# A change to a kernel

A Trainium2 kernel in raw Bass. Each change is traced through the code before it is run; then its result is given, and at the end why.

## The inputs

From the reference program:

~~~python
kernel_name = 'mk_macaron_d1_jaxref_r8_f244ec'
_drawn_inputs = setup_inputs
def setup_inputs(seed: int=0):
    np.random.seed(seed)
    _w = jnp.asarray
    def _L0_attn_setup():
        import jax, jax.numpy as jnp
        import numpy as np
        B, T, D, P, ALPHA, PR = (4, 512, 128, 64, 4, 64)
        key = jax.random.key(seed)
        ks = jax.random.split(key, 9)
        g = lambda k, shape, scale: jax.random.normal(k, shape, jnp.float32) * scale
        return {'x': jax.random.normal(ks[0], (B, T, D), jnp.float32), 'W_toP': g(ks[1], (D, P), D ** (-0.5)), 'W_U': g(ks[2], (D, P, ALPHA), D ** (-0.5)), 'W_F': g(ks[3], (D, P), D ** (-0.5)), 'W_V': g(ks[4], (P, ALPHA), 1.0), 'W_lam': g(ks[5], (P, PR), P ** (-0.5)), 'B_mat': g(ks[6], (P, PR), P ** (-0.5)), 'C_mat': g(ks[7], (PR, P), PR ** (-0.5)), 'W_fromP': g(ks[8], (P, D), P ** (-0.5))}
    _L0_attn_in = _L0_attn_setup()
    def _L0_ffn_setup():
        import jax, jax.numpy as jnp
        import numpy as np
        HIDDEN = 128
        NUM_EXPERTS = 8
        TOP_K = 2
        B, S = (2, 256)
        key = jax.random.key(seed)
        k1, k2, k3, k4, k5 = jax.random.split(key, 5)
        d, dff, E = (HIDDEN, 4 * HIDDEN, NUM_EXPERTS)
        x = jax.random.normal(k1, (B, S, d), dtype=jnp.float32)
        W1 = jax.random.normal(k2, (E, d, dff), dtype=jnp.float32) * (1.0 / np.sqrt(d))
        b1 = jax.random.normal(k3, (E, dff), dtype=jnp.float32) * 0.01
        W2 = jax.random.normal(k4, (E, dff, d), dtype=jnp.float32) * (1.0 / np.sqrt(dff))
        b2 = jax.random.normal(k5, (E, d), dtype=jnp.float32) * 0.01
        return {'x': x, 'W1': W1, 'b1': b1, 'W2': W2, 'b2': b2}
    _L0_ffn_in = _L0_ffn_setup()
    _d = {'L0_attn_x': _L0_attn_in['x'], 'L0_attn_W_toP': _L0_attn_in['W_toP'], 'L0_attn_W_U': _L0_attn_in['W_U'], 'L0_attn_W_F': _L0_attn_in['W_F'], 'L0_attn_W_V': _L0_attn_in['W_V'], 'L0_attn_W_lam': _L0_attn_in['W_lam'], 'L0_attn_B_mat': _L0_attn_in['B_mat'], 'L0_attn_C_mat': _L0_attn_in['C_mat'], 'L0_attn_W_fromP': _L0_attn_in['W_fromP'], 'L0_ffn_W1': _L0_ffn_in['W1'], 'L0_ffn_b1': _L0_ffn_in['b1'], 'L0_ffn_W2': _L0_ffn_in['W2'], 'L0_ffn_b2': _L0_ffn_in['b2']}
    _x0 = _d['L0_attn_x']
    _d['L0_attn_x'] = jax.random.normal(jax.random.fold_in(jax.random.key(seed), 1), (16, 512, 128), dtype=_x0.dtype)
    del _x0
    return _d
def setup_inputs(seed=0):
    import zlib
    import numpy as np
    out = dict(_drawn_inputs(seed))
    spreads = {}
    factors = {'L0_ffn_b1': 8.0, 'L0_ffn_b2': 8.0}
    for name, (base, spread) in spreads.items():
        noise = np.random.default_rng([zlib.crc32(name.encode()), seed]).standard_normal(out[name].shape)
        drawn = base * np.exp(spread * noise) if base else spread * noise
        out[name] = jnp.asarray(drawn.astype(out[name].dtype))
    for name, factor in factors.items():
        out[name] = (out[name] * factor).astype(out[name].dtype)
    return out
~~~

## The kernel

This version passes the check below. Parts that the changes do not touch are left out, as marked.

~~~python
from contextlib import ExitStack
import concourse.bass as bass
from concourse import mybir
F32, F16, I32 = mybir.dt.float32, mybir.dt.float16, mybir.dt.int32
ALU = mybir.AluOpType
ACT = mybir.ActivationFunctionType
AX = mybir.AxisListType
PE_E, ACT_E, DVE_E = mybir.EngineType.PE, mybir.EngineType.Activation, mybir.EngineType.DVE
P = 128
EPS = 1e-5
def macaron_kernel(nc, x, W_toP, W_U, W_F, W_V, W_lam, B_mat, C_mat, W_fromP, W1, b1, W2, b2, out):
    B, T, D = x.shape
    E, _, DFF = W1.shape
    R = W_lam.shape[1]
    NA = W_U.shape[2]
    N = B * T
    NT = N // P
    FT = 256
    SUB = FT // P
    NJ = N // FT + E - 1
    NB = NJ * SUB
    CH = DFF // P
    RW = D + 2
    SLOTS = 4
    AHEAD, BEHIND = 3, 2
    XC = 8
    NX = NT // XC
    NPAIR = B // 2
    BY_DVE = 5
    GRP = 16
    WS = CH * 2 * P
# ... lines 32 to 35 left out
    with ExitStack() as ctx:
        def sb(name, shape, dt=F32):
            return ctx.enter_context(nc.sbuf_tensor(name, shape, dt))
        def sem(name):
            return ctx.enter_context(nc.semaphore(name))
        rows = nc.dram_tensor("rows", [N + 1, RW], F32, kind="Internal").ap()
        x1d = nc.dram_tensor("x1d", [N, D], F32, kind="Internal").ap()
        rows_t = rows[1:N + 1, :].rearrange("(t p) d -> p t d", p=P)
        x1_t = x1d.rearrange("(t p) d -> p t d", p=P)
        ps = ctx.enter_context(nc.psum_tensor("ps", [P, 8, 512], F32))
        H = [ps[:, 2 * e:2 * e + 2, :].rearrange("p a (b n) -> p (a b) n", n=FT) for e in range(2)]
        Y = [ps[:, 4 + k, :].rearrange("p (s n) -> p s n", s=SUB) for k in range(2)]
        XTP = ps[:, 6, 0:FT]
        X = sb("X", [P, NT, RW])
        bn = sb("bn", [P, NT, 6])
# ... lines 51 to 59 left out
        fold1 = sb("fold1", [P, P])
        diag2 = sb("diag2", [P, P])
        minus16 = sb("minus16", [P, P], F16)
        b2r = sb("b2r", [P, E, D])
        b2t = sb("b2t", [P, E, D])
        onehot_b = sb("onehot_b", [P, NT // GRP, P, GRP], F16)
        onehot_a = sb("onehot_a", [P, NT // GRP, NB, GRP], F16)
        iota_rep = sb("iota_rep", [P, P, GRP], F16)
# ... lines 68 to 72 left out
        scl = scl_i[:].bitcast(F32)
        sbit = sb("sbit", [P, 3], I32)
        ident = sb("ident", [P, P])
# ... lines 76 to 104 left out
        tcmp = sb("tcmp", [P, NJ + 1, E])
        tcls = sb("tcls", [P, NJ + 1])
        tcl1 = sb("tcl1", [P, NJ + 1])
        tabf = sb("tabf", [P, 3, NJ + 1])
        tab_w = sb("tab_w", [P, NJ + 1, 2], I32)
        tab_b2 = sb("tab_b2", [P, NJ + 1], I32)
        l_a = sb("l_a", [P, NT])
# ... lines 112 to 117 left out
        G = [sb(f"G{k}", [P, SUB, RW]) for k in range(SLOTS)]
# ... lines 119 to 121 left out
        hhi = [[sb(f"hhi{k}{e}", [P, CH, FT], F16) for e in range(2)] for k in range(2)]
        hlo = [[sb(f"hlo{k}{e}", [P, CH, FT], F16) for e in range(2)] for k in range(2)]
        O = [sb(f"O{k}", [P, SUB, D]) for k in range(SLOTS)]
# ... lines 125 to 141 left out
        XN = [pool2[:, k * XC * D:(k + 1) * XC * D].rearrange("p (t d) -> p t d", d=D) for k in range(2)]
        NXT = 3
        pool3 = onehot_b[:].rearrange("p g n t -> p (g n t)").bitcast(F32)
        XT = [z.rearrange("p (h t) -> p h t", h=2) for z in (
            pool2[:, 2 * XC * D:3 * XC * D], pool2[:, 3 * XC * D:4 * XC * D], pool3[:, 0:XC * D])]
        FG = pool1[:, 0:T]
        UU, LAM, SS = ([pool1[:, (1 + 2 * i + k) * T:(2 + 2 * i + k) * T] for k in range(2)] for i in range(3))
        x_in = [sem(f"x_in{c}") for c in range(NX)]
        x1_in = [sem(f"x1_in{c}") for c in range(NX)]
        w_in = [sem(f"w_in{i}") for i in range(4)]
# ... lines 152 to 161 left out
        scale_ready = sem("scale_ready")
# ... lines 163 to 168 left out
        w_rest = sem("w_rest")
        w_lo = sem("w_lo")
        b2_sum = sem("b2_sum")
        b2_ready = sem("b2_ready")
        att_pool = sem("att_pool")
        att_t = sem("att_t")
        att_ts = sem("att_ts")
        att_m = sem("att_m")
# ... lines 177 to 191 left out
        table_ready = sem("table_ready")
# ... lines 193 to 197 left out
        h_ready = [sem(f"h_ready{e}") for e in range(2)]
        hi_done = [sem(f"hi_done{e}") for e in range(2)]
        lo_done = [sem(f"lo_done{e}") for e in range(2)]
        res_done = sem("res_done")
        y_ready = sem("y_ready")
        y_half = sem("y_half")
        o_ready = sem("o_ready")
        scat = [sem(f"scat{k}") for k in range(SLOTS)]
        mxn0 = sem("mxn0")
# ... lines 207 to 218 left out
        def of_slot(k):
            return (NJ - k + SLOTS - 1) // SLOTS
        class Tile:
            def __init__(self, r, j):
                self.r, self.j = r, j
                self.k, self.slot = j % 2, j % SLOTS
            def __add__(self, n):
                return Tile(self.r, self.j + n)
            def done(self):
                return self.r * NJ + self.j + 1
            def moved(self):
                return 16 * SUB * (self.r * of_slot(self.slot) + self.j // SLOTS + 1)
            def valid(self):
                return 0 <= self.j < NJ
        def table(engine, tab, width, top):
            def load(j):
                _, vals = nc.values_load_multi_w_load_instructions(
                    tab[0:1, j * width:(j + 1) * width], engines=[engine], min_val=0, max_val=top,
                    skip_runtime_bounds_check_because="the table is worked out from classes clamped to 0 .. E - 1")
                return vals
            return load
        tok_pool = (1, 3)
        def fused(v, link, out, tmp, in0, scalar, in1, op0, op1):
            if v is nc.vector:
                return v.scalar_tensor_tensor(out=out, in0=in0, scalar=scalar, in1=in1, op0=op0, op1=op1)
            link(v.tensor_scalar(tmp, in0, scalar, None, op0))
            return v.tensor_tensor(out, tmp, in1, op1)
# ... lines 246 to 264 left out
        def class_sum(v, link, t0, n):
            s = slice(t0, t0 + n)
            link(v.tensor_tensor(l_a[:, s], X[:, s, 0], X[:, s, 1], ALU.add))
            link(v.tensor_tensor(l_b[:, s], l_a[:, s], l_m[:, s], ALU.subtract))
            return v.tensor_tensor(cls_s[:, s], l_b[:, s], l_y[:, s], ALU.mult)
        def chain(eng, step_done):
            count = [0]
            def link(ins, tiles=None):
                count[0] += 1
                ins.then_inc(step_done, 1)
                if tiles:
                    tiles.pop(0)()
                eng.wait_ge(step_done, count[0])
            return link
        @block.sync
        def _(sp):
            for c in range(NX):
                sp.dma_start(X[:, c * XC:(c + 1) * XC, 0:D], x_t[:, c * XC:(c + 1) * XC, :]).then_inc(x_in[c], 16)
            sp.wait_ge(x_in[NX // 2], 16)
            sp.dma_start(w1r[:], W1.rearrange("e d f -> d e f")).then_inc(w_in[0], 16)
            sp.dma_start(w2r[:], W2.rearrange("e (c p) d -> p e c d", p=P)).then_inc(w_in[2], 16)
            sp.dma_start(b2r[:], b2.rearrange("e d -> (e d)")[None, :].to_broadcast([P, E * D]).rearrange(
                "p (e d) -> p e d", e=E)).then_inc(w_in[3], 16)
            sp.wait_ge(const_dve, 1)
            sp.dma_start(rows[0:1, :], zeros[0:1, 0:RW]).then_inc(zero_row, 16)
            sp.wait_ge(stats_ready, 1)
            for g in range(2):
                s = slice(g * NT // 2, (g + 1) * NT // 2)
                sp.dma_start(rows_t[:, s, :], X[:, s, :]).then_inc(rows_out[0], 16)
            sp.wait_ge(b1_lo, 1)
            for half, src in enumerate((b1h, b1l)):
                sp.dma_start(w1s[P - 1:P, :, half * DFF:(half + 1) * DFF], src[:]).then_inc(b1_in, 16)
            sp.wait_ge(rows_out[0], 32)
            for k in range(SLOTS):
                sp.wait_ge(scat[k], 16 * SUB * of_slot(k))
            for c in range(NX):
                sp.dma_start(X[:, c * XC:(c + 1) * XC, 0:D], x1_t[:, c * XC:(c + 1) * XC, :]).then_inc(x1_in[c], 16)
            for g in range(NPAIR // 2):
                sp.wait_ge(ln3_ready[g], 1)
                s = slice(2 * g * XC, 2 * (g + 1) * XC)
                sp.dma_start(rows_t[:, s, :], X[:, s, :]).then_inc(rows_out[1], 16)
            sp.wait_ge(rows_out[1], 16 * NPAIR // 2)
            for k in range(SLOTS):
                sp.wait_ge(scat[k], 2 * 16 * SUB * of_slot(k))
        @block.gpsimd
        def _(pool):
# ... lines 311 to 334 left out
            g.tensor_copy(wB[:, 0:R], wf[:]).then_inc(att_pool, 1)
            def exponent(col, bound):
                link(g.tensor_scalar(sbit[:, col], bound.bitcast(I32), 2.0 ** -23, 60.0, ALU.mult, ALU.max))
                link(g.tensor_scalar(sbit[:, col], sbit[:, col], -0.5, (156.0 + 254.0) / 2 - 0.25, ALU.mult, ALU.add))
            def power(col):
                return g.tensor_scalar(scl_i[:, col], sbit[:, col], 2.0 ** 23, None, ALU.mult)
            c1, c2, c3 = slice(0, 1), slice(1, 2), slice(2, 3)
            pool.wait_ge(sum_in, 1)
            link(g.tensor_scalar(sums[:, c2], sums[:, c2], 4.0, None, ALU.mult))
            link(g.tensor_scalar(sums[:, c1], sums[:, c1], 4.0 * D, None, ALU.mult))
            link(g.tensor_tensor(sums[:, c1], sums[:, c1], sums[:, c2], ALU.add))
            exponent(c1, sums[:, c1])
            power(c1).then_inc(scale_ready, 1)
            pool.wait_ge(b1_hi, 2)
            g.tensor_tensor(b1l[:], b1f[:], b1h[:], ALU.subtract).then_inc(b1_lo, 1)
            pool.wait_ge(sum_in, 2)
            exponent(c2, sums[:, c3])
            power(c2).then_inc(scale_ready, 1)
            link(g.tensor_tensor(sbit[:, c3], sbit[:, c1], sbit[:, c2], ALU.add))
            link(g.tensor_scalar(sbit[:, c3], sbit[:, c3], -1.0, 3.0 * 127.0 - 2.0, ALU.mult, ALU.add))
            power(c3).then_inc(scale_ready, 1)
            pool.wait_ge(w_in[3], 16)
            g.tensor_tensor(b2t[:, 0:E - 1, :], b2r[:, 0:E - 1, :], b2r[:, 1:E, :], ALU.add)
            g.tensor_tensor(b2t[:, E - 1, :], b2r[:, E - 1, :], b2r[:, 0, :], ALU.add).then_inc(b2_sum, 1)
            def middle():
                for g3 in range(NPAIR // 2 - 1):
                    pool.wait_ge(bn3_done, g3 + 1)
                    link(moments(g, link, 2 * g3 * XC, 2 * XC))
                    class_sum(g, link, 2 * g3 * XC, 2 * XC).then_inc(ln3_ready[g3], 1)
            for r in range(2):
                if r == 1:
                    middle()
                for k in range(tok_pool[r]):
                    pool.wait_ge(sel_a, sum(tok_pool[:r]) + k + 1)
                    g.tensor_tensor(onehot_a[:, k], onehot_a[:, k], tokid[:, None, k * GRP:(k + 1) * GRP].to_broadcast(
                        [P, NB, GRP]), ALU.mult).then_inc(tok_by[0], 1)
                dst = x1d if r == 0 else out.rearrange("b t d -> (b t) d")
                def gather(tile, idx):
                    for s in range(SUB):
                        nc.gpsimd.indirect_dma_start(
                            out=G[tile.slot][:, s, :], out_offset=None, in_=rows,
                            in_offset=bass.IndirectOffsetOnAxis(ap=idx[:, s:s + 1], axis=0)).then_inc(gath[tile.slot], 16)
                def scatter(tile, idx):
                    for s in range(SUB):
                        nc.gpsimd.indirect_dma_start(
                            out=dst, out_offset=bass.IndirectOffsetOnAxis(ap=idx[:, SUB + s:SUB + s + 1], axis=0),
                            in_=O[tile.slot][:, s, :], in_offset=None,
                            bounds_check=N - 1, oob_is_err=False).then_inc(scat[tile.slot], 16)
                pool.wait_ge(route_ready, 1 + r)
                pool.wait_ge(rows_out[r], 32 if r == 0 else 16 * (NPAIR // 2))
                pool.wait_ge(zero_row, 16)
                for m in range(AHEAD):
                    gather(Tile(r, m), places[:, m, :])
                pool.wait_ge(back_ready, 1 + r)
                for j in range(NJ + BEHIND):
                    tile, idx = Tile(r, j), places[:, j + AHEAD, :]
                    if j + AHEAD < NJ:
                        if j >= 1:
                            pool.wait_ge(res_done, (tile + -1).done())
                        gather(tile + AHEAD, idx)
                    if j >= BEHIND:
                        pool.wait_ge(o_ready, (tile + -BEHIND).done())
                        scatter(tile + -BEHIND, idx)
        @block.scalar
        def _(act):
            nc.scalar.dma_start(b1r[:], b1).then_inc(w_in[1], 16)
            nc.scalar.dma_start(wtop[:], W_toP).then_inc(a_in, 16)
            nc.scalar.dma_start(wu[:], W_U).then_inc(a_in, 16)
# ... lines 403 to 413 left out
            nc.scalar.activation(iota_rep[:], iota_f[:].rearrange("p (n a) -> p n a", a=1).to_broadcast([P, P, GRP]),
                                 ACT.Copy).then_inc(iota_ready, 1)
            act.wait_ge(att_t, 1)
            nc.scalar.activation(wtT[:], ps[0:R, 5, 0:P], ACT.Copy)
# ... lines 418 to 439 left out
            act.wait_ge(sum_pe, 2)
            nc.scalar.activation(sums[:, 2:3], ps[:, 6, 2:3], ACT.Copy).then_inc(sum_in, 1)
            def half_of(i, lo):
                e = i % E
                if i < E:
                    return w1s[0:P - 1, e, lo * DFF:(lo + 1) * DFF], ps[0:P - 1, 2 + i % 4, :]
                return w2s[:, e, :, lo * P:(lo + 1) * P], ps[:, 2 + i % 4, :].rearrange("p (c d) -> p c d", d=D)
            def w_high(i):
                act.wait_ge(w_full, i + 1)
                dst, src = half_of(i, 0)
                nc.scalar.activation(dst, src, ACT.Copy).then_inc(w_hi, 1)
            def w_low(i):
                act.wait_ge(w_rest, i + 1)
                dst, src = half_of(i, 1)
                nc.scalar.activation(dst, src, ACT.Copy).then_inc(w_lo, 1)
            w_high(0)
            for i in range(1, 2 * E):
                if i == E - 1:
                    act.wait_ge(scale_ready, 2)
                    nc.scalar.activation(diag2[:], ident[:], ACT.Identity, scale=scl[:, 1:2]).then_inc(diag_ready, 1)
                w_high(i)
                w_low(i - 1)
            w_low(2 * E - 1)
            act.wait_ge(b2_sum, 1)
            nc.scalar.activation(b2t[:], b2t[:], ACT.Copy, scale=0.25).then_inc(b2_ready, 1)
            def ffn(r):
                def high(tile, e):
                    act.wait_ge(h_ready[e], tile.done())
                    if tile.j >= 2:
                        act.wait_ge(y_ready, (tile + -2).done())
                    nc.scalar.activation(hhi[tile.k][e][:], H[e], ACT.Relu).then_inc(hi_done[e], 1)
                def x_high(tile):
                    act.wait_ge(xt_ready, tile.done())
                    if tile.j >= 2:
                        act.wait_ge(h_ready[1], (tile + -2).done())
                    nc.scalar.activation(xhi[tile.k][:], XTP, ACT.Copy).then_inc(xhi_ready, 1)
                def normalise(tile):
                    act.wait_ge(gath[tile.slot], tile.moved())
                    if tile.j >= 1:
                        act.wait_ge(xt_ready, (tile + -1).done())
                    for s in range(SUB):
                        g = G[tile.slot]
                        ins = nc.scalar.activation(xn[:, s, 0:D - 1], g[:, s, 0:D - 1], ACT.Identity,
                                                   bias=g[:, s, D:D + 1], scale=g[:, s, D + 1:D + 2])
                    ins.then_inc(xn_ready, 1)
                normalise(Tile(r, 0))
                x_high(Tile(r, 0))
                normalise(Tile(r, 1))
                for j in range(NJ):
                    tile = Tile(r, j)
                    high(tile, 0)
                    if j + 1 < NJ:
                        x_high(tile + 1)
                    if j + 2 < NJ:
                        normalise(tile + 2)
                    high(tile, 1)
            ffn(0)
            def evac(q):
                act.wait_ge(mxt, q + 1)
                if q >= NXT:
                    act.wait_ge(mout, 2 * (q - NXT + 1))
                nc.scalar.activation(XT[q % NXT][:], ps[:, 0:2, :], ACT.Copy).then_inc(mev, 1)
            def norm(q, h):
                act.wait_ge(ln2_ready[q // 2], 1)
                if q >= 2:
                    act.wait_ge(mxt, q - 1)
                for u in range(h * XC // 2 if q else BY_DVE, (h + 1) * XC // 2):
                    t = q * XC + u
                    ins = nc.scalar.activation(XN[q % 2][:, u, :], X[:, t, 0:D], ACT.Identity,
                                               bias=X[:, t, D:D + 1], scale=X[:, t, D + 1:D + 2])
                ins.then_inc(mxn, 1)
# ... lines 511 to 534 left out
        def _(pe):
# ... lines 536 to 544 left out
            def warm(n, bank=0):
                for _ in range(n):
                    nc.tensor.matmul(ps[:, bank, :], ones16[:], ones_row[:], start=True, stop=True)
            sort_warm = (30, 6, 6, 0)
            def w_times(i):
                e = i % E
                if i == 0:
                    pe.wait_ge(att_w, 1)
                    pe.wait_ge(diag_ready, 1)
                if i == E:
                    pe.wait_ge(diag_ready, 2)
                if i >= 4:
                    pe.wait_ge(w_lo, i - 3)
                src = w1r[:, e, :] if i < E else w2r[:, e].rearrange("p c d -> p (c d)")
                nc.tensor.matmul(ps[:, 2 + i % 4, :], (fold1 if i < E else diag2)[:], src, start=True, stop=False,
                                 skip_group_check=True).then_inc(w_full, 1)
            def w_less(i):
                e = i % E
                pe.wait_ge(w_hi, i + 1)
                k, src = (P - 1, w1s[0:P - 1, e, 0:DFF]) if i < E else (P, w2s[:, e, :, 0:P])
                nc.tensor.matmul(ps[:, 2 + i % 4, :], minus16[0:k, :], src, start=False, stop=True,
                                 skip_group_check=True).then_inc(w_rest, 1)
            def sort(r):
                pe.wait_ge(oh_ready, r + 1)
                o = oh[:].rearrange("p e t -> p (e t)")
                nc.tensor.matmul(ps[:, 0, :], upper16[:], o, start=True, stop=True)
                nc.tensor.matmul(ps[:, 1, :], ones16[:], o, start=True, stop=True).then_inc(rank_ready, 1)
                if r == 0:
                    pe.wait_ge(sq_done, 1)
                    nc.tensor.matmul(ps[:, 6, 0:2], ones[:], sq[:, 0:2], start=True, stop=True).then_inc(sum_pe, 1)
                    w_times(0)
                    w_times(1)
                    pe.wait_ge(sq_done, 2)
                    nc.tensor.matmul(ps[:, 6, 2:3], ones[:], sq[:, 2:3], start=True, stop=True,
                                     skip_group_check=True).then_inc(sum_pe, 1)
                    w_times(2)
                    w_less(0)
                    w_times(3)
                    w_less(1)
                    w_less(2)
                for t in range(NT):
                    g, u = t // GRP, t % GRP
                    if u == 0 and r == 0:
                        for i in range(4 + 2 * g, 6 + 2 * g):
                            w_times(i)
                            w_less(i - 1)
                    if u == 0 and r == 1:
                        warm(sort_warm[g], 4)
                    if u == 0:
                        pe.wait_ge(sel_b, r * (NT // GRP) + g + 1)
                        if g < tok_pool[r]:
                            pe.wait_ge(tok_by[0], sum(tok_pool[:r]) + g + 1)
                        else:
                            pe.wait_ge(tok_by[1], r * (NT // GRP) + g + 1 - sum(tok_pool[:r + 1]))
                    ins = nc.tensor.matmul(ps[:, 7, g * NB:(g + 1) * NB], onehot_b[:, g, :, u], onehot_a[:, g, :, u],
                                           start=(t == 0), stop=(t == NT - 1), skip_group_check=True)
                ins.then_inc(perm_ready, 1)
            def ffn(r):
                load, held = table(PE_E, tab_w[:].rearrange("p j e -> p (j e)"), 2, (E - 1) * WS), {}
                w1v = w1s[:].rearrange("p e f -> p (e f)")
                w2v = w2s[:].rearrange("p e c f -> p (e c f)")
                def layer1(tile, e):
                    pe.wait_ge(xlo_ready, tile.done())
                    if tile.j >= 1:
                        pe.wait_ge(lo_done[e], (tile + -1).done())
                    for c in range(CH):
                        hi = w1v[:, bass.ds(held[tile.j][e] + c * P, P)]
                        lo = w1v[:, bass.ds(held[tile.j][e] + DFF + c * P, P)]
                        o = H[e][:, c, :]
                        nc.tensor.matmul(o, hi, xhi[tile.k][:], start=True, stop=False)
                        nc.tensor.matmul(o, hi, xlo[tile.k][:], start=False, stop=False)
                        ins = nc.tensor.matmul(o, lo, xhi[tile.k][:], start=False, stop=True)
                    ins.then_inc(h_ready[e], 1)
                def layer2(tile, e):
                    pe.wait_ge(lo_done[e], tile.done())
                    if e == 0 and tile.j >= 2:
                        pe.wait_ge(o_ready, (tile + -2).done())
                    for c in range(CH):
                        w = w2v[:, bass.ds(held[tile.j][e] + c * 2 * P, 2 * P)]
                        wh = w2v[:, bass.ds(held[tile.j][e] + c * 2 * P, P)]
                        for s in range(SUB):
                            tok = slice(s * P, (s + 1) * P)
                            first = e == 0 and c == 0 and s == 0
                            nc.tensor.matmul(Y[tile.k][:, s, :], hhi[tile.k][e][:, c, tok], w,
                                             start=first, stop=False, skip_group_check=True)
                            ins = nc.tensor.matmul(Y[tile.k][:, s, 0:P], hlo[tile.k][e][:, c, tok], wh, start=False,
                                                   stop=(e == 1 and c == CH - 1), skip_group_check=True)
                    if e == 1:
                        ins.then_inc(y_ready, 1)
                def step(tile):
                    now, nxt, was = tile.valid(), (tile + 1).valid(), tile.j >= 1
                    early = tile.j == NJ - 1
                    if now:
                        layer1(tile, 0)
                    if nxt:
                        pe.wait_ge(xn_ready, (tile + 1).done())
                        if tile.j >= 0:
                            pe.wait_ge(xlo_ready, tile.done())
                        for s in range(SUB):
                            ins = nc.tensor.transpose(XTP[:, s * P:(s + 1) * P], xn[:, s, :], ident[:])
                        ins.then_inc(xt_ready, 1)
                    if tile.j == -1:
                        warm(5)
                    if early:
                        layer1(tile, 1)
                    if was:
                        layer2(tile + -1, 0)
                    if now and not early:
                        layer1(tile, 1)
                    if was:
                        layer2(tile + -1, 1)
                pe.wait_ge(table_ready, 1 + r)
                for j in range(-1, NJ + 1):
                    if 0 <= j < NJ:
                        held[j] = load(j)
                    step(Tile(r, j))
                    held.pop(j - 1, None)
            sort(0)
            for i in range(12, 2 * E):
                w_times(i)
                w_less(i - 1)
            w_less(2 * E - 1)
            pe.wait_ge(w_lo, 2 * E)
            pe.wait_ge(b1_in, 32)
            warm(8)
            ffn(0)
            def xpose(q):
                if q == 0:
                    pe.wait_ge(mxn0, 1)
                pe.wait_ge(mxn, 2 * q + 1)
                if q >= 1:
                    pe.wait_ge(mev, q)
                for u in range(XC):
                    ins = nc.tensor.transpose(ps[:, u // 4, (u % 4) * P:(u % 4 + 1) * P], XN[q % 2][:, u, :], ident[:])
                ins.then_inc(mxt, 1)
            def outp(q, h):
                pe.wait_ge(mscan, q + 1)
                if q >= 1:
                    pe.wait_ge(mx2, 2 * q - 1 + h)
                for u in range(4):
                    o = ps[:, 5 + h, u * P:(u + 1) * P]
                    nc.tensor.matmul(o, XT[q % NXT][:, h, u * P:(u + 1) * P], m1[:], start=True, stop=False)
                    ins = nc.tensor.matmul(o, SS[q % 2][:, u * P:(u + 1) * P], m2[h][:], start=False, stop=True)
                ins.then_inc(mout, 1)
# ... lines 689 to 716 left out
        def _(dve):
            v = nc.vector
            link = chain(dve, dve_step)
            def row_stats(c):
                for t in range(c * XC, (c + 1) * XC):
                    ins = v.bn_stats(bn[:, t, :], X[:, t, 0:D])
                return ins
# ... lines 724 to 754 left out
            def sort(r):
# ... lines 756 to 787 left out
                for g in range(NT // GRP):
# ... lines 789 to 797 left out
                    v.tensor_tensor(onehot_b[:, g], iota_rep[:], b_h[:, None, s].to_broadcast([P, P, GRP]),
                                    ALU.is_equal).then_inc(sel_b, 1)
                dve.wait_ge(perm_ready, r + 1)
                gp = ps[:, 7, 0:NT // GRP * NB].rearrange("p (g n) -> p g n", n=NB)
                link(v.scalar_tensor_tensor(out=gm[:], in0=gp, scalar=0.0, in1=goff[:].rearrange(
                    "p (g a) -> p g a", a=1).to_broadcast([P, NT // GRP, NB]), op0=ALU.is_gt, op1=ALU.mult))
                link(v.tensor_tensor(gm[:], gm[:], gp, ALU.add))
                link(v.tensor_reduce(g_f[:], gm[:].rearrange("p g n -> p n g"), AX.X, ALU.add))
                v.tensor_copy(places[:, 0:NJ, 0:SUB], g_f[:].rearrange("p (j s) -> p j s", s=SUB)).then_inc(route_ready, 1)
                link(v.tensor_scalar(s_f[:], g_f[:], 0.0, float(2 * N + 1), ALU.is_equal, ALU.mult))
                v.scalar_tensor_tensor(out=places[:, AHEAD + BEHIND:, SUB:2 * SUB], in0=g_f[:].rearrange("p (j s) -> p j s", s=SUB),
# ... lines 809 to 813 left out
                link(v.tensor_scalar(tcls[:], tcls[:], float(E - 1), None, ALU.min))
                link(v.tensor_scalar(tcl1[:], tcls[:], float(E - 1), -float(E), ALU.is_ge, ALU.mult))
                link(v.scalar_tensor_tensor(out=tcl1[:], in0=tcls[:], scalar=1.0, in1=tcl1[:], op0=ALU.add, op1=ALU.add))
                for col, (src, by) in enumerate(((tcls, WS), (tcl1, WS), (tcls, D))):
                    ins = v.tensor_scalar(tabf[:, col, :], src[:], float(by), None, ALU.mult)
                link(ins)
                v.tensor_copy(tab_w[:], tabf[:, 0:2, :].rearrange("p c j -> p j c"))
                v.tensor_copy(tab_b2[:], tabf[:, 2, :]).then_inc(table_ready, 1)
            sort(0)
            dve.wait_ge(b2_ready, 1)
            dve.wait_ge(scale_ready, 3)
            def ffn(r):
                load = table(DVE_E, tab_b2[:], 1, (E - 1) * D)
                b2v = b2t[:].rearrange("p e d -> p (e d)")
                def x_low(tile):
                    dve.wait_ge(xhi_ready, tile.done())
                    v.tensor_tensor(xlo[tile.k][:], XTP, xhi[tile.k][:], ALU.subtract).then_inc(xlo_ready, 1)
                def low(tile, e):
                    dve.wait_ge(hi_done[e], tile.done())
                    v.scalar_tensor_tensor(out=hlo[tile.k][e][:], in0=H[e], scalar=0.0, in1=hhi[tile.k][e][:], op0=ALU.max,
                                           op1=ALU.subtract).then_inc(lo_done[e], 1)
                def residual(tile):
                    b2e = b2v[:, bass.ds(load(tile.j)[0], D)]
                    dve.wait_ge(gath[tile.slot], tile.moved())
                    if tile.j >= SLOTS:
                        dve.wait_ge(scat[tile.slot], (tile + -SLOTS).moved())
                    for s in range(SUB):
                        ins = v.tensor_tensor(O[tile.slot][:, s, :], G[tile.slot][:, s, 0:D], b2e, ALU.add)
                    ins.then_inc(res_done, 1)
                def collect(tile):
                    o = O[tile.slot][:]
                    dve.wait_ge(y_ready, tile.done())
                    v.scalar_tensor_tensor(out=o, in0=Y[tile.k][:, :, 0:P], scalar=scl[:, 2:3], in1=o, op0=ALU.mult,
                                           op1=ALU.add).then_inc(y_half, 1)
                    dve.wait_ge(y_half, tile.done())
                    v.scalar_tensor_tensor(out=o, in0=Y[tile.k][:, :, P:2 * P], scalar=scl[:, 2:3], in1=o,
                                           op0=ALU.mult, op1=ALU.add).then_inc(o_ready, 1)
                x_low(Tile(r, 0))
                for j in range(NJ):
                    tile = Tile(r, j)
                    low(tile, 0)
                    if j + 1 < NJ:
                        x_low(tile + 1)
                    residual(tile)
                    low(tile, 1)
                    if j >= 1:
                        collect(tile + -1)
                collect(Tile(r, NJ - 1))
            ffn(0)
            def stats2(g):
                def tile(t):
                    if t % XC == 0:
                        dve.wait_ge(x1_in[t // XC], 16)
                    ins = v.bn_stats(bn[:, t, :], X[:, t, 0:D])
                    if t == 2 * (g + 1) * XC - 1:
                        ins.then_inc(bn2_done, 1)
                return [lambda t=t: tile(t) for t in range(2 * g * XC, 2 * (g + 1) * XC)]
            def stats3(q, h):
                def tile(t):
                    ins = v.bn_stats(bn[:, t, :], X[:, t, 0:D])
                    if t % (2 * XC) == 2 * XC - 1:
                        ins.then_inc(bn3_done, 1)
                return [lambda t=t: tile(t) for t in range(q * XC + 4 * h, q * XC + 4 * h + 4)]
            def run(tiles):
                while tiles:
                    tiles.pop(0)()
            def finish2(g, tiles):
                def filled(ins):
                    link(ins, tiles)
                dve.wait_ge(bn2_done, g + 1)
                moments(v, filled, 2 * g * XC, 2 * XC).then_inc(ln2_ready[g], 1)
            def add_out(q, tiles=None):
                for h in range(2):
                    dve.wait_ge(mout, 2 * q + h + 1)
                    s = slice(q * XC + 4 * h, q * XC + 4 * h + 4)
                    v.tensor_tensor(X[:, s, 0:D], X[:, s, 0:D], ps[:, 5 + h, :].rearrange("p (t d) -> p t d", d=D),
                                    ALU.add).then_inc(mx2, 1)
                    if tiles is None:
                        dve.wait_ge(mx2, 2 * q + h + 1)
                        run(stats3(q, h))
                    else:
                        tiles += stats3(q, h)
                dve.wait_ge(mx2, 2 * q + 2)
# ... lines 897 to 934 left out
_INS = ['L0_attn_x', 'L0_attn_W_toP', 'L0_attn_W_U', 'L0_attn_W_F', 'L0_attn_W_V', 'L0_attn_W_lam',
        'L0_attn_B_mat', 'L0_attn_C_mat', 'L0_attn_W_fromP', 'L0_ffn_W1', 'L0_ffn_b1', 'L0_ffn_W2', 'L0_ffn_b2']
def kernel(**inputs):
# ... lines 938 to 943 left out
    for name in _INS:
        a = _np.ascontiguousarray(inputs[name])
        arrays[f"in_{name}"] = a
        args.append(nc.dram_tensor(f"in_{name}", a.shape, _mybir.dt.from_np(a.dtype), kind="ExternalInput").ap())
    shape = inputs['L0_attn_x'].shape
    args.append(nc.dram_tensor("out_0", shape, _mybir.dt.float32, kind="ExternalOutput").ap())
# ... lines 950 to 953 left out
~~~

## The check

Each version is built for the chip and then run in the instruction-level simulator with its race detector on. The run must end, and the outputs must be finite and agree with the reference within bounds. A version can fail by a data race, a semaphore race, a deadlock, NaN or inf, wrong values, a read of memory that it has not written, or a refusal by the build. The simulator fills memory that was never written with NaN and refuses most reads of bytes that still belong to an earlier tile.

## Change 1, to the kernel above

~~~diff
--- before.py
+++ after.py
@@ -21,7 +21,7 @@
     NB = NJ * SUB
     CH = DFF // P
     RW = D + 2
-    SLOTS = 4
+    SLOTS = 6
     AHEAD, BEHIND = 3, 2
     XC = 8
     NX = NT // XC
@@ -44,7 +44,8 @@
         x1_t = x1d.rearrange("(t p) d -> p t d", p=P)
         ps = ctx.enter_context(nc.psum_tensor("ps", [P, 8, 512], F32))
         H = [ps[:, 2 * e:2 * e + 2, :].rearrange("p a (b n) -> p (a b) n", n=FT) for e in range(2)]
-        Y = [ps[:, 4 + k, :].rearrange("p (s n) -> p s n", s=SUB) for k in range(2)]
+        YT = [ps[:, 4 + k, 0:FT] for k in range(2)]
+        YB = [ps[:, 4 + k, FT:2 * FT].rearrange("p (s n) -> p s n", s=SUB) for k in range(2)]
         XTP = ps[:, 6, 0:FT]
         X = sb("X", [P, NT, RW])
         bn = sb("bn", [P, NT, 6])
@@ -60,8 +61,10 @@
         fold1 = sb("fold1", [P, P])
         diag2 = sb("diag2", [P, P])
         minus16 = sb("minus16", [P, P], F16)
-        b2r = sb("b2r", [P, E, D])
-        b2t = sb("b2t", [P, E, D])
+        b2r = sb("b2r", [E, 2, D])
+        b2s = sb("b2s", [E, D])
+        b2t = sb("b2t", [P, E])
+        yt = [sb(f"yt{k}", [P, FT]) for k in range(2)]
         onehot_b = sb("onehot_b", [P, NT // GRP, P, GRP], F16)
         onehot_a = sb("onehot_a", [P, NT // GRP, NB, GRP], F16)
         iota_rep = sb("iota_rep", [P, P, GRP], F16)
@@ -105,7 +108,7 @@
         tcmp = sb("tcmp", [P, NJ + 1, E])
         tcls = sb("tcls", [P, NJ + 1])
         tcl1 = sb("tcl1", [P, NJ + 1])
-        tabf = sb("tabf", [P, 3, NJ + 1])
+        tabf = sb("tabf", [P, 2, NJ + 1])
         tab_w = sb("tab_w", [P, NJ + 1, 2], I32)
         tab_b2 = sb("tab_b2", [P, NJ + 1], I32)
         l_a = sb("l_a", [P, NT])
@@ -169,7 +172,10 @@
         w_rest = sem("w_rest")
         w_lo = sem("w_lo")
         b2_sum = sem("b2_sum")
+        b2_t = sem("b2_t")
         b2_ready = sem("b2_ready")
+        yt_ready = sem("yt_ready")
+        yb_ready = sem("yb_ready")
         att_pool = sem("att_pool")
         att_t = sem("att_t")
         att_ts = sem("att_ts")
@@ -198,9 +204,7 @@
         h_ready = [sem(f"h_ready{e}") for e in range(2)]
         hi_done = [sem(f"hi_done{e}") for e in range(2)]
         lo_done = [sem(f"lo_done{e}") for e in range(2)]
-        res_done = sem("res_done")
         y_ready = sem("y_ready")
-        y_half = sem("y_half")
         o_ready = sem("o_ready")
         scat = [sem(f"scat{k}") for k in range(SLOTS)]
         mxn0 = sem("mxn0")
@@ -283,8 +287,9 @@
             sp.wait_ge(x_in[NX // 2], 16)
             sp.dma_start(w1r[:], W1.rearrange("e d f -> d e f")).then_inc(w_in[0], 16)
             sp.dma_start(w2r[:], W2.rearrange("e (c p) d -> p e c d", p=P)).then_inc(w_in[2], 16)
-            sp.dma_start(b2r[:], b2.rearrange("e d -> (e d)")[None, :].to_broadcast([P, E * D]).rearrange(
-                "p (e d) -> p e d", e=E)).then_inc(w_in[3], 16)
+            sp.dma_start(b2r[:, 0, :], b2).then_inc(w_in[3], 16)
+            sp.dma_start(b2r[0:E - 1, 1, :], b2[1:E, :]).then_inc(w_in[3], 16)
+            sp.dma_start(b2r[E - 1:E, 1, :], b2[0:1, :]).then_inc(w_in[3], 16)
             sp.wait_ge(const_dve, 1)
             sp.dma_start(rows[0:1, :], zeros[0:1, 0:RW]).then_inc(zero_row, 16)
             sp.wait_ge(stats_ready, 1)
@@ -353,9 +358,8 @@
             link(g.tensor_tensor(sbit[:, c3], sbit[:, c1], sbit[:, c2], ALU.add))
             link(g.tensor_scalar(sbit[:, c3], sbit[:, c3], -1.0, 3.0 * 127.0 - 2.0, ALU.mult, ALU.add))
             power(c3).then_inc(scale_ready, 1)
-            pool.wait_ge(w_in[3], 16)
-            g.tensor_tensor(b2t[:, 0:E - 1, :], b2r[:, 0:E - 1, :], b2r[:, 1:E, :], ALU.add)
-            g.tensor_tensor(b2t[:, E - 1, :], b2r[:, E - 1, :], b2r[:, 0, :], ALU.add).then_inc(b2_sum, 1)
+            pool.wait_ge(w_in[3], 48)
+            g.tensor_tensor(b2s[:], b2r[:, 0, :], b2r[:, 1, :], ALU.add).then_inc(b2_sum, 1)
             def middle():
                 for g3 in range(NPAIR // 2 - 1):
                     pool.wait_ge(bn3_done, g3 + 1)
@@ -389,8 +393,8 @@
                 for j in range(NJ + BEHIND):
                     tile, idx = Tile(r, j), places[:, j + AHEAD, :]
                     if j + AHEAD < NJ:
-                        if j >= 1:
-                            pool.wait_ge(res_done, (tile + -1).done())
+                        if j + AHEAD >= SLOTS:
+                            pool.wait_ge(o_ready, (tile + (AHEAD - SLOTS)).done())
                         gather(tile + AHEAD, idx)
                     if j >= BEHIND:
                         pool.wait_ge(o_ready, (tile + -BEHIND).done())
@@ -460,9 +464,17 @@
                 w_high(i)
                 w_low(i - 1)
             w_low(2 * E - 1)
-            act.wait_ge(b2_sum, 1)
-            nc.scalar.activation(b2t[:], b2t[:], ACT.Copy, scale=0.25).then_inc(b2_ready, 1)
+            act.wait_ge(b2_t, 1)
+            nc.scalar.activation(b2t[:], ps[:, 6, FT:FT + E], ACT.Copy, scale=0.25).then_inc(b2_ready, 1)
             def ffn(r):
+                load = table(ACT_E, tab_b2[:], 1, E - 1)
+                def turn(tile):
+                    bias = b2t[:, bass.ds(load(tile.j)[0], 1)]
+                    act.wait_ge(y_ready, tile.done())
+                    if tile.j >= 2:
+                        act.wait_ge(yb_ready, (tile + -2).done())
+                    nc.scalar.activation(yt[tile.k][:], YT[tile.k], ACT.Identity, bias=bias,
+                                         scale=scl[:, 2:3]).then_inc(yt_ready, 1)
                 def high(tile, e):
                     act.wait_ge(h_ready[e], tile.done())
                     if tile.j >= 2:
@@ -482,6 +494,9 @@
                         ins = nc.scalar.activation(xn[:, s, 0:D - 1], g[:, s, 0:D - 1], ACT.Identity,
                                                    bias=g[:, s, D:D + 1], scale=g[:, s, D + 1:D + 2])
                     ins.then_inc(xn_ready, 1)
+                act.wait_ge(table_ready, 1 + r)
+                act.wait_ge(scale_ready, 3)
+                act.wait_ge(b2_ready, 1)
                 normalise(Tile(r, 0))
                 x_high(Tile(r, 0))
                 normalise(Tile(r, 1))
@@ -493,6 +508,9 @@
                     if j + 2 < NJ:
                         normalise(tile + 2)
                     high(tile, 1)
+                    if j >= 1:
+                        turn(tile + -1)
+                turn(Tile(r, NJ - 1))
             ffn(0)
             def evac(q):
                 act.wait_ge(mxt, q + 1)
@@ -618,21 +636,25 @@
                 def layer2(tile, e):
                     pe.wait_ge(lo_done[e], tile.done())
                     if e == 0 and tile.j >= 2:
-                        pe.wait_ge(o_ready, (tile + -2).done())
+                        pe.wait_ge(yt_ready, (tile + -2).done())
                     for c in range(CH):
-                        w = w2v[:, bass.ds(held[tile.j][e] + c * 2 * P, 2 * P)]
-                        wh = w2v[:, bass.ds(held[tile.j][e] + c * 2 * P, P)]
-                        for s in range(SUB):
-                            tok = slice(s * P, (s + 1) * P)
-                            first = e == 0 and c == 0 and s == 0
-                            nc.tensor.matmul(Y[tile.k][:, s, :], hhi[tile.k][e][:, c, tok], w,
-                                             start=first, stop=False, skip_group_check=True)
-                            ins = nc.tensor.matmul(Y[tile.k][:, s, 0:P], hlo[tile.k][e][:, c, tok], wh, start=False,
-                                                   stop=(e == 1 and c == CH - 1), skip_group_check=True)
+                        hi = w2v[:, bass.ds(held[tile.j][e] + c * 2 * P, P)]
+                        lo = w2v[:, bass.ds(held[tile.j][e] + c * 2 * P + P, P)]
+                        first, last = e == 0 and c == 0, e == 1 and c == CH - 1
+                        nc.tensor.matmul(YT[tile.k], hi, hhi[tile.k][e][:, c, :], start=first, stop=False)
+                        nc.tensor.matmul(YT[tile.k], hi, hlo[tile.k][e][:, c, :], start=False, stop=False)
+                        ins = nc.tensor.matmul(YT[tile.k], lo, hhi[tile.k][e][:, c, :], start=False, stop=last)
                     if e == 1:
                         ins.then_inc(y_ready, 1)
+                def turn_back(tile):
+                    pe.wait_ge(yt_ready, tile.done())
+                    if tile.j >= 2:
+                        pe.wait_ge(o_ready, (tile + -2).done())
+                    for s in range(SUB):
+                        ins = nc.tensor.transpose(YB[tile.k][:, s, :], yt[tile.k][:, s * P:(s + 1) * P], ident[:])
+                    ins.then_inc(yb_ready, 1)
                 def step(tile):
-                    now, nxt, was = tile.valid(), (tile + 1).valid(), tile.j >= 1
+                    now, nxt, was = tile.valid(), (tile + 1).valid(), 1 <= tile.j <= NJ
                     early = tile.j == NJ - 1
                     if now:
                         layer1(tile, 0)
@@ -645,6 +667,8 @@
                         ins.then_inc(xt_ready, 1)
                     if tile.j == -1:
                         warm(5)
+                    if tile.j >= 2:
+                        turn_back(tile + -2)
                     if early:
                         layer1(tile, 1)
                     if was:
@@ -654,7 +678,7 @@
                     if was:
                         layer2(tile + -1, 1)
                 pe.wait_ge(table_ready, 1 + r)
-                for j in range(-1, NJ + 1):
+                for j in range(-1, NJ + 2):
                     if 0 <= j < NJ:
                         held[j] = load(j)
                     step(Tile(r, j))
@@ -664,6 +688,8 @@
                 w_times(i)
                 w_less(i - 1)
             w_less(2 * E - 1)
+            pe.wait_ge(b2_sum, 1)
+            nc.tensor.transpose(ps[:, 6, FT:FT + E], b2s[:], ident[0:E, 0:E]).then_inc(b2_t, 1)
             pe.wait_ge(w_lo, 2 * E)
             pe.wait_ge(b1_in, 32)
             warm(8)
@@ -814,17 +840,13 @@
                 link(v.tensor_scalar(tcls[:], tcls[:], float(E - 1), None, ALU.min))
                 link(v.tensor_scalar(tcl1[:], tcls[:], float(E - 1), -float(E), ALU.is_ge, ALU.mult))
                 link(v.scalar_tensor_tensor(out=tcl1[:], in0=tcls[:], scalar=1.0, in1=tcl1[:], op0=ALU.add, op1=ALU.add))
-                for col, (src, by) in enumerate(((tcls, WS), (tcl1, WS), (tcls, D))):
-                    ins = v.tensor_scalar(tabf[:, col, :], src[:], float(by), None, ALU.mult)
+                for col, src in enumerate((tcls, tcl1)):
+                    ins = v.tensor_scalar(tabf[:, col, :], src[:], float(WS), None, ALU.mult)
                 link(ins)
                 v.tensor_copy(tab_w[:], tabf[:, 0:2, :].rearrange("p c j -> p j c"))
-                v.tensor_copy(tab_b2[:], tabf[:, 2, :]).then_inc(table_ready, 1)
+                v.tensor_copy(tab_b2[:], tcls[:]).then_inc(table_ready, 1)
             sort(0)
-            dve.wait_ge(b2_ready, 1)
-            dve.wait_ge(scale_ready, 3)
             def ffn(r):
-                load = table(DVE_E, tab_b2[:], 1, (E - 1) * D)
-                b2v = b2t[:].rearrange("p e d -> p (e d)")
                 def x_low(tile):
                     dve.wait_ge(xhi_ready, tile.done())
                     v.tensor_tensor(xlo[tile.k][:], XTP, xhi[tile.k][:], ALU.subtract).then_inc(xlo_ready, 1)
@@ -832,32 +854,22 @@
                     dve.wait_ge(hi_done[e], tile.done())
                     v.scalar_tensor_tensor(out=hlo[tile.k][e][:], in0=H[e], scalar=0.0, in1=hhi[tile.k][e][:], op0=ALU.max,
                                            op1=ALU.subtract).then_inc(lo_done[e], 1)
-                def residual(tile):
-                    b2e = b2v[:, bass.ds(load(tile.j)[0], D)]
+                def collect(tile):
+                    dve.wait_ge(yb_ready, tile.done())
                     dve.wait_ge(gath[tile.slot], tile.moved())
                     if tile.j >= SLOTS:
                         dve.wait_ge(scat[tile.slot], (tile + -SLOTS).moved())
-                    for s in range(SUB):
-                        ins = v.tensor_tensor(O[tile.slot][:, s, :], G[tile.slot][:, s, 0:D], b2e, ALU.add)
-                    ins.then_inc(res_done, 1)
-                def collect(tile):
-                    o = O[tile.slot][:]
-                    dve.wait_ge(y_ready, tile.done())
-                    v.scalar_tensor_tensor(out=o, in0=Y[tile.k][:, :, 0:P], scalar=scl[:, 2:3], in1=o, op0=ALU.mult,
-                                           op1=ALU.add).then_inc(y_half, 1)
-                    dve.wait_ge(y_half, tile.done())
-                    v.scalar_tensor_tensor(out=o, in0=Y[tile.k][:, :, P:2 * P], scalar=scl[:, 2:3], in1=o,
-                                           op0=ALU.mult, op1=ALU.add).then_inc(o_ready, 1)
+                    v.tensor_tensor(O[tile.slot][:], YB[tile.k], G[tile.slot][:, :, 0:D], ALU.add).then_inc(o_ready, 1)
                 x_low(Tile(r, 0))
                 for j in range(NJ):
                     tile = Tile(r, j)
                     low(tile, 0)
                     if j + 1 < NJ:
                         x_low(tile + 1)
-                    residual(tile)
+                    if j >= 2:
+                        collect(tile + -2)
                     low(tile, 1)
-                    if j >= 1:
-                        collect(tile + -1)
+                collect(Tile(r, NJ - 2))
                 collect(Tile(r, NJ - 1))
             ffn(0)
             def stats2(g):
~~~

### Trace

1. Hunks in order.
- `SLOTS` 4 to 6: more `G`, `O`, `gath`, `scat`.
- `Y` replaced by `YT[k]` = bank 4+k columns 0:256 and `YB[k]` = bank 4+k columns 256:512.
- `b2r` [8,2,128], `b2s` [8,128], `b2t` [128,8], new `yt[k]` [128,256]; `tabf` shrinks to 2 rows.
- Semaphores: `b2_t`, `yt_ready`, `yb_ready` added; `res_done`, `y_half` removed.
- SP: three `b2` loads on `w_in[3]`; Pool waits 48, one add into `b2s`.
- Pool gather waits `o_ready` of `tile + (AHEAD - SLOTS)`.
- ACT: copies `ps[:, 6, 256:264]` to `b2t`; new `turn` reads `YT`, writes `yt`; three waits open `ffn`.
- PE: `layer2` accumulates transposed into `YT`; new `turn_back` transposes `yt` into `YB`; loop runs to `NJ + 1`; `b2s` transposed into bank 6.
- DVE: `tab_b2` holds classes; `residual` gone; `collect` adds `YB` and `G` into `O`, two tiles late; waits on `b2_ready`, `scale_ready` move to ACT.

2. Numbers: N = 8192, NT = 64, E = 8, NJ = 32 + 7 = 39, SUB = 2, CH = 4, WS = 1024. `done()` for r = 0 is j + 1.

3. Space per partition. Added: two `G` at 2·130·4 = 1040 B, two `O` at 1024 B, two `yt` at 1024 B, `b2s` 512 B: 6688 B. Freed: `b2r` 4096 to 1024, `b2t` 4096 to 32, `tabf` 160 B: 7296 B. The printed allocations shrink by about 600 B. Semaphores grow by five if `gath` follows `SLOTS`; its definition is left out.

4. Bias path. `w_in[3]` gets 3 × 16 = 48 from exactly these three loads, and Pool waits for the total. `b2r[:, 1, :]` rows 0..6 and row 7 are both filled. `b2s` goes through `b2_sum` to the transpose, out [128,8] with `ident[0:8, 0:8]`, then `b2_t` to ACT. Earlier bank 6 users: `ps[:, 6, 2:3]` is read by ACT before `w_high(15)`, and `w_less(15)` waits `w_hi >= 16` ahead of the transpose. Later: `xn_ready` for tile 0 comes from `normalise`, now behind `act.wait_ge(b2_ready, 1)`, so the first `XTP` transpose into bank 6 follows the copy's completion. `turn` reads column `tcls[j]` in 0..7, matching `top = E - 1`. The bias lies along partitions d, as `YT` does, and the formula scale·Y + 0.25(b2[e] + b2[e+1]) + x is kept. `bias` carries a register-held offset; the Trainium skill does not say whether an activation's pointer operand may have one, so this remains an open build risk.

5. Order of work. PE step j: `layer1(j,0)`, transposes for j+1, `turn_back(j-2)`, `layer2(j-1,0)`, `layer1(j,1)`, `layer2(j-1,1)`. ACT trip j: `high(j,0)`, `x_high(j+1)`, `normalise(j+2)`, `high(j,1)`, `turn(j-1)`. DVE trip j: `low(j,0)`, `x_low(j+1)`, `collect(j-2)`, `low(j,1)`.

6. Is there a wait cycle? `turn(j-1)` needs `y_ready >= j`, raised at the end of step j, and `yb_ready` of j-3 from step j-1. `turn_back(j-2)` in step j needs `turn(j-2)` from ACT trip j-1, which needs only step j-1, and `o_ready` of j-4 from DVE trip j-2. `collect(j-2)` needs `turn_back(j-2)`, issued in step j before `layer1(j,1)`, which `low(j,1)` needs. `normalise(j+2)` needs gather j+2, issued in Pool trip j-1 after `collect(j-4)` and after Pool trip j-2's scatter of tile j-4, same condition. Last trips: step 38 runs `layer1(38,1)` early, waiting `lo_done[1]` of tile 37; step 39 runs `turn_back(37)`, `layer2(38)`; step 40 has `was` false and runs `turn_back(38)`; `held[38]` is popped after step 39. Each new semaphore counts 39 a round. No cycle forms.

7. `G` and `O` slots. Gather of tile 6 (j = 3) into slot 0 waits `o_ready >= 1`, `collect(0)`, the last reader; `normalise(0)` precedes it through `xn_ready`. `collect(6)` waits `scat[0] >= 32` from `scatter(0)`. `of_slot(0..2)` = 7, `of_slot(3..5)` = 6, total 39. These close.

8. `yt[k]` reuse: `turn(j)` waits `yb_ready` of j-2, the transposes that read it. `YT[k]` reuse: `layer2(j,0)` waits `yt_ready` of j-2. `YB[k]` reuse: `turn_back(j)` waits `o_ready` of j-2. Byte for byte each buffer is guarded.

9. `YT[k]` and `YB[k]` share bank 4+k on all 128 partitions. Can two engines be in one bank at once? Follow tiles 0 and 2, both k = 0, bank 4.
- Step 2: `turn_back(0)` writes `YB[0]`, raises `yb_ready` to 1.
- DVE trip 2: `collect(0)` reads `YB[0]`, raises `o_ready` to 1, then `low(2,1)` is issued.
- Step 3: `layer2(2,0)` writes `YT[0]` with `start=True`. Its waits are now `lo_done[0] >= 3` and `yt_ready >= 1`; the old `o_ready` wait is removed.
- `low(2,0)` stands before `collect(0)` on DVE, so `lo_done[0] >= 3` says nothing of it.

10. Does another wait of step 3 cover `collect(0)`? `layer1(3,0)` waits `xlo_ready >= 4` from `x_low(3)`, issued in trip 2 just before `collect(0)`, and `lo_done[0] >= 3`. The transposes wait `xn_ready >= 5`: `normalise(4)` follows `high(2,0)` and gather 4, which Pool trip 1 issues with no wait since 1 + 3 < 6. `turn_back(1)` waits `yt_ready >= 2`: `turn(1)` follows `high(2,1)` and `y_ready >= 2`, which rest on `lo_done` values up to 2, from DVE trip 1. `lo_done[1] >= 3`, the first signal raised after `collect(0)`, is awaited only by `layer1(3,1)`, after `layer2(2,0)`. Nothing orders PE's write of bank 4 columns 0:256 against DVE's read of columns 256:512.

11. Middle trip, j = 20: `layer2(19,0)` into bank 5 against `collect(17)` in DVE trip 19. `turn_back(18)` waits `o_ready >= 17`, `collect(16)`, bank 4. Gather 21 waited `collect(15)`. The gap repeats on every tile from 2 on; only step 38's early `layer1(38,1)` covers one.

12. The Trainium skill, "PSUM — Partial Sum Buffer", states that two engines on one bank × quadrant collide even at disjoint columns, and that guards go by bank. The pair in step 10 is such a conflict.

13. Other bank pairs. `turn(j)` against `turn_back(j)`: ordered by `yt_ready`. `turn(j)` against `collect(j-2)`: `y_ready` of j follows `layer2(j,1)`, waiting `lo_done[1]` of j+... only of tile j, `low(j,1)`, which is issued after `collect(j-2)` in trip j, so that pair has a later DVE signal behind it. Written-bits: `turn_back(j)` lands in step j+2, between the groups of tiles j and j+2, and `first` restarts each group, so sums are intact. The mixer between the rounds and the DVE's second round call are left out.

14. Weighing. Counts, slots, values and wait chains close. The register-offset bias is a possible refusal that the printed lines cannot settle. The unordered pair `layer2(2,0)` against `collect(0)` in bank 4 exists on every schedule as a missing order and is met in step 3 of the first round. The forecast is a PSUM bank conflict reported as a data race; a pass needs the detector to overlook disjoint columns.

Verdict before the run: it fails with a data race (chance of passing: 17 in 100).

### Result

The version failed with a data race.

~~~text
PsumBankConflict: PSUM bank conflict (core 0): PE WRITE(ps) and the earlier DVE READ(ps) both use PSUM bank 4, partitions 0-31, and nothing orders them: the earlier instruction is DVE instruction #169 and engine PE is only synchronized with DVE instructions through #168.
Prior Instruction I-19354 : DVE TensorTensor wait:S[gath0]>=32 out=[dt.float32@O0_set:[[256, 128], [1, 256]]] in=[dt.float32@ps_set+2304:[[4096, 128], [1, 256]], dt.float32@G0_set:[[260, 128], [130, 2], [1, 128]]] op=AluOpType.add  update:S[o_ready]++1
Current Instruction I-4244 :  PE Matmult out=[dt.float32@ps_set+2048:[[4096, 128], [1, 256]]] in=[dt.float16@hhi00_set:[[1024, 128], [1, 256]], dt.float16@w2s_set:R[PE_tmp_4242][[8192, 128], [1, 128]]] start_tensor_calc=True stop_tensor_calc=False tile_size=(128, 128) tile_position=(0, 0) 
~~~

## Trying a fix

Steps 9 and 10 found it: DVE #169 is `collect(0)` reading `YB[0]` at ps+2304, and PE I-4244 is `layer2(2,0)` writing `YT[0]` at ps+2048, both in bank 4. `layer2` must await `o_ready` instead of `yt_ready`, which `turn_back(0)` already awaited.

~~~diff
--- before.py
+++ after.py
@@ -637,5 +637,5 @@
                     pe.wait_ge(lo_done[e], tile.done())
                     if e == 0 and tile.j >= 2:
-                        pe.wait_ge(yt_ready, (tile + -2).done())
+                        pe.wait_ge(o_ready, (tile + -2).done())
                     for c in range(CH):
                         hi = w2v[:, bass.ds(held[tile.j][e] + c * 2 * P, P)]
~~~

Each `layer2(j,0)` now follows `collect(j-2)`, so DVE has left the bank. No cycle arises: `collect(j-2)` runs in DVE trip j and needs only PE step j, while `layer2(j,0)` stands in step j+1. `turn_back(j-2)` keeps the order after `turn(j-2)`. Counts and space are unchanged. The remaining risk is a later fault, in the second round or the left-out lines, that the early stop at tile 2 hid. Chance of passing: 87 in 100.

The patched version passed the check.

The pass confirms that the new wait orders the bank and that no second fault follows in the check; a chip was not tried. It cures the fault, giving up the overlap of `layer2(j,0)` with `collect(j-2)`. "must await `o_ready` instead" is too strong: awaiting both would also order them. "needs only PE step j" is false: `collect` also waits on `gath` and `scat`. The `o_ready` wait in `turn_back` is now redundant.

## Why change 1 failed

The rule comes from the Trainium skill, "PSUM — Partial Sum Buffer": two engines must not use one bank × quadrant at once, even at disjoint columns. Before the change `layer2` waited `o_ready` of `tile + -2`, raised by the last DVE read of that bank; `yt_ready` covers only ACT's read. On a chip the harm comes when the accesses overlap in time: that page gives status 1004 and mostly wrong read data.

The trace in hindsight. Steps 9 and 10 decided it: they named the unordered pair and the removed wait.

Step 10 has one false word: `lo_done[1] >= 3` "is awaited only by `layer1(3,1)`". `layer2(2,1)` waits for the same value; both follow `layer2(2,0)`, so the finding stands. Step 6's "Each new semaphore counts 39 a round" is true of `yt_ready` and `yb_ready` only; `b2_t` is raised once.

The doubt of steps 4 and 14 over the register-offset `bias` is settled for the build and the simulator: the patched version keeps it and passes. Step 3's semaphore count rested on the left-out `gath` definition. Step 13 left the mixer and the second round unchecked; the passing run covers both in the simulator.

To carry over. When a change packs two buffers into one PSUM bank, or swaps the wait in front of a matmul group, list every engine that touches that bank and check that any two accesses by different engines to one bank × quadrant are ordered, reads and writes alike, and not only those to the same columns.
